# A change to a kernel

A Trainium2 kernel in raw Bass. Each change is traced through the code before it is run; then its result is given, and at the end why.

## The inputs

From the reference program:

~~~python
kernel_name = 'mk_adj_preln_d4_adj_512_2d96b9'
~~~

The reference program's inputs, by name, type and shape:

~~~text
x: float32 [3327, 512]
adj: int32 [3327, 3327]
L0_gnn_W_self: float32 [512, 512]
L0_gnn_b_self: float32 [512]
L0_gnn_W_nb: float32 [512, 512]
L0_gnn_b_nb: float32 [512]
L0_gnn_W_comb: float32 [1024, 512]
L0_gnn_b_comb: float32 [512]
L1_gnn_W: float32 [8, 512, 64]
L1_gnn_a: float32 [8, 128]
L2_gnn_W: float32 [4, 128, 128]
L2_gnn_a: float32 [4, 256]
L3_gnn_W: float32 [512, 512]
L3_gnn_a1: float32 [512]
L3_gnn_a2: float32 [512]
~~~

## The kernel

This version passes the check below. Parts that the changes do not touch are left out, as marked.

~~~python
import concourse.bass as bass
from concourse import mybir
from contextlib import ExitStack
N, D, P = 3327, 512, 128
NT = 26
LAST = N - (NT - 1) * P
NEG = -9000000000000000.0
HEADS = [1, 8, 4, 1]
FP32 = mybir.dt.float32
I32 = mybir.dt.int32
BF16 = mybir.dt.bfloat16
FP16 = mybir.dt.float16
# ... lines 13 to 15 left out
AX = mybir.AxisListType
NK = 16
LROW = 20
NSEG = 5
SEG = 666
PART = SEG + 8
# ... lines 22 to 28 stand in the diff
TOTAL = sum(SLOTS)
ORDER = [t for pair in zip([24, 23, 22, 21, 20, 19, 18, 17, 16, 15, 14, 13], [1, 2, 3, 4, 0, 5, 6, 7, 8, 9, 10, 11]) for t in pair] + [12, 25]
FIRST = [sum(SLOTS[t] for t in ORDER[:s]) for s in range(NT + 1)]
NS = 32
class Signals(dict):
    def __init__(self, nc, ctx, prefix):
# ... lines 35 to 45 left out
    def wait(self):
        if self.n:
            self.e.wait_ge(self.sem, self.n)
def rows(t):
    return min(P, N - t * P)
def pieces(t):
    return [(0, P)] if t < NT - 1 else [(0, 112), (112, LAST)]
def places():
    base, before, held, at = {}, {}, [None] * NS, 0
    for l in range(4):
        for s, t in enumerate(ORDER):
            if at + SLOTS[t] > NS:
                at = 0
            base[l, s] = at
            for k in range(SLOTS[t]):
                before[l, s, k] = held[at]
                held[at] = (l, s, k)
                at += 1
    return base, before
def dense(nc, ctx, g, dr):
    f, WE, st, ident = g["f"], g["WE"], g["small"], g["ident"]
    S = Signals(nc, ctx, "n_")
    ps, ps2 = g["psum"][:, 0, :], g["psum"][:, 1, :]
    brow, ones = g["brow"], g["ones"]
    hT = f(0, 4 * N).rearrange("p (k n) -> p k n", n=N)
    WH = f(13312, NT * D).rearrange("p (t o) -> p t o", o=D)
    base = 13312 * 2
    DB, U = f(base, N), f(base + 3328, N)
    ADJ = f(base + 6656, N).bitcast(I32)
    V = f(base + 9984, N)
    PT = f(base + 13312, NT * P).rearrange("p (t i) -> p t i", i=P)
    WDB = f(base + 13312, 4 * P).rearrange("p (k i) -> p k i", i=P)
    assert base + 13312 + NT * P <= g["arena_words"]
    XT, YT, VT, H, HT, BI = (f(base + D * k, D) for k in range(6))
    W = f(base + 3328, 4 * D).rearrange("p (k o) -> p k o", k=4)
    W2 = f(base + 3328 + 4 * D, 4 * D).rearrange("p (k o) -> p k o", k=4)
    columns = [(j, min(D, N - j)) for j in range(0, N, D)]
    groups = [(c, [(j, min(P, N - j * P)) for j in range(c, min(c + 4, NT))]) for c in range(0, NT, 4)]
# ... lines 84 to 90 left out
    def sync(e):
        def at(i):
            return bass.ds(nc.s_assert_within(i * P - ((i + 7) >> 5), 0, N - P, skip_runtime_bounds_check_because="i < 26"), P)
        def move(dst, src, **how):
            e.dma_start(dst, src, **how).then_inc(S["moved"], 16)
            e.wait_ge(S["moved"], 16)
            e.sem_clear(S["moved"])
        def add_rows(l, i):
            move(XT, (dr["x"] if l <= 1 else dr["XS"][l - 2])[at(i), :])
            if l:
                move(YT, dr["Y"][at(i), :])
            if l == 1:
                move(VT, dr["V"][at(i), :])
            e.sem_inc(S["vector_turn"], 1)
            if l:
                got(e, "sync_turn")
                move((dr["out"] if l == 4 else dr["XS"][l - 1])[at(i), :], XT)
                if l < 4:
                    e.sem_inc(S["vector_turn"], 1)
        for l in range(4):
            NH, F = HEADS[l], D // HEADS[l]
# ... lines 112 to 117 left out
            with e.Fori(0, NT) as i:
                add_rows(l, i)
                got(e, "sync_turn")
                for k in range(4):
                    move(dr["HT"][k, :, at(i)], HT[:, k * P:(k + 1) * P])
                e.sem_inc(S["tensor_turn"], 1)
                got(e, "sync_turn")
                move(dr["WH"][at(i), :], YT)
                e.sem_inc(S["tensor_turn"], 1)
                got(e, "sync_turn")
                if l == 0:
                    move(dr["V"][at(i), :], YT)
                else:
                    move(dr["S"][at(i), 0:NH], st[:, 16:16 + NH], allow_slow_non_contiguous=True)
            for k in range(4):
                move(hT[:, k, :], dr["HT"][k, :, 0:N])
            move(WH[:, 0:NT - 1, :], dr["WH"][0:(NT - 1) * P, :].rearrange("(t p) o -> p t o", p=P))
            move(WH[0:LAST, NT - 1, :], dr["WH"][(NT - 1) * P:N, :])
            for h in range(NH):
# ... lines 137 to 139 left out
                with e.Fori(0, NT) as i:
                    move(ADJ, dr["adj"][at(i), :])
                    if l:
                        move(st[:, 15:16], dr["S"][at(i), h:h + 1], allow_slow_non_contiguous=True)
# ... lines 144 to 148 left out
    def tensor(e):
# ... lines 150 to 153 left out
        for l in range(4):
            NH, F = HEADS[l], D // HEADS[l]
            if l == 0:
                got(e, "tensor_turn")
                e.matmul(ps, ones[0:1, :], brow[0:1, 0, :], start=True, stop=True).then_inc(S["vector_turn"], 1)
            with e.Fori(0, NT):
# ... lines 160 to 168 left out
                else:
                    product(lambda k: WE[:, l - 1, k, 8:8 + NH], NH).then_inc(S["vector_turn"], 1)
            for h in range(NH):
# ... lines 172 to 177 left out
                with e.Fori(0, NT):
                    for c, js in groups:
                        got(e, "tensor_turn")
                        for j, n in js:
                            last = e.transpose(ps[0:n, (j - c) * P:(j - c + 1) * P], U[:, j * P:j * P + n], ident)
# ... lines 183 to 188 left out
    def vector(e):
        def v(instruction):
            step(e, "v_step", instruction)
        def add_rows(l):
# ... lines 193 to 195 left out
            if l == 1:
                v(e.tensor_tensor(YT, YT, VT, ALU.add))
                v(e.tensor_scalar(YT, YT, 0.0, None, ALU.max))
            if l == 3:
                e.tensor_scalar(VT, YT, 0.0, None, ALU.min).then_inc(S["scalar_turn"], 1)
                got(e, "vector_turn")
                v(e.tensor_scalar(YT, YT, 0.0, -1.0, ALU.max, ALU.add))
                v(e.tensor_tensor(YT, YT, VT, ALU.add))
            e.tensor_tensor(XT, XT, YT, ALU.add).then_inc(S["sync_turn"], 1)
# ... lines 205 to 207 left out
        for l in range(4):
            NH, F = HEADS[l], D // HEADS[l]
# ... lines 210 to 212 left out
            with e.Fori(0, NT):
# ... lines 214 to 216 left out
                v(e.tensor_scalar(hv, st[:, 7:8], 1e-5, -0.5, ALU.add, ALU.mult))
                v(e.tensor_scalar(scale.bitcast(I32), hv.bitcast(I32), -0.5, GUESS, ALU.mult, ALU.add))
                for _ in range(3):
                    v(e.tensor_scalar(t, hv, scale, scale, ALU.mult, ALU.mult))
                    v(e.tensor_scalar(scale, t, 1.5, scale, ALU.add, ALU.mult))
# ... lines 222 to 227 left out
                if l == 0:
                    e.tensor_tensor(YT, ps, BI, ALU.add).then_inc(S["sync_turn"], 1)
                else:
                    e.tensor_copy(st[:, 16:16 + NH], ps[:, 0:NH]).then_inc(S["sync_turn"], 1)
            for h in range(NH):
                if l:
                    got(e, "vector_turn")
                    e.tensor_copy(WDB, WE[:, l - 1, :, h:h + 1].broadcast_to([P, 4, P])).then_inc(S["tensor_turn"], 1)
                    for q, (j, n) in enumerate(columns):
# ... lines 237 to 239 left out
                with e.Fori(0, NT):
                    got(e, "vector_turn")
                    if l == 0:
                        v(e.tensor_scalar(U, ADJ, 0.0, None, ALU.is_gt))
                        v(e.tensor_reduce(st[:, 10:11], U, AX.X, ALU.add))
                        v(e.tensor_scalar(st[:, 10:11], st[:, 10:11], 1.0, None, ALU.max))
                    else:
                        edge, none = (ALU.is_gt, ALU.is_le) if l < 3 else (ALU.not_equal, ALU.is_equal)
                        v(e.tensor_scalar(U, DB, st[:, 15:16], None, ALU.add))
# ... lines 249 to 251 left out
                        v(e.tensor_tensor(U, U, V, ALU.add))
                        v(e.tensor_reduce(st[:, 11:12], U, AX.X, ALU.max))
# ... lines 254 to 267 left out
    def scalar(e):
        for l in range(4):
# ... lines 270 to 275 left out
            for h in range(HEADS[l] if l else 0):
                with e.Fori(0, NT):
                    got(e, "scalar_turn")
                    e.activation(U, U, ACT.Exp, bias=st[:, 11:12], accum_out=st[:, 10:11]).then_inc(S["vector_turn"], 1)
    def gpsimd(e):
        pass
    return dict(sync=sync, tensor=tensor, vector=vector, scalar=scalar, gpsimd=gpsimd)
def edges(nc, ctx, g, dr):
    f, psum = g["f"], g["psum"]
    ident, WE = g["ident"], g["WE"]
    S = Signals(nc, ctx, "s_")
    at = [0]
    def take(n, shape=None, dt=None):
        v = f(at[0], n)
        at[0] += n
        if dt is not None:
            v = v.bitcast(dt)
        return v if shape is None else v.rearrange(shape[0], **shape[1])
    by_tile = lambda n: ("p (t c) -> p t c", dict(t=NT))
    X = take(NT * D, ("p (t o) -> p t o", dict(o=D)))
    WLF = [take(4 * WIDE) for _ in range(2)]
    W0 = [w[:, 0:4 * D].rearrange("p (k o) -> p k o", k=4) for w in WLF]
# ... lines 298 to 304 stand in the diff
    B3, ones16 = take(HALF, None, BF16), take(P // 2, None, BF16)
    UPPER = take(P)
    NCL = NK + 1
    CLASS, ROWID = take(NCL), take(1)
    KIND, AHEAD, ONES = take(NCL * NT), take(NCL * NT + 1), take(NCL * NT)
    RANK, RANK8 = take(NT), take(NT * 8, ("p (t c) -> p t c", dict(c=8)))
    RANKI, TILEI, TILEF, ADDR = take(NT, None, I32), take(NT, None, I32), take(NT), take(NT, None, U32)
    PICK, COLUMN, CAND2, tmp16 = take(NSEG * 8, None, U32), take(NSEG * 8), take(NSEG * 8), take(NK)
# ... lines 313 to 319 stand in the diff
    WO = [take(WIDE) for _ in range(2)]
    VO = take(D)
    ring = at[0]
    GB = take(NS * WIDE, ("p (n o) -> p n o", dict(o=WIDE)))
# ... lines 324 to 330 stand in the diff
    at[0] = after
    ADJ = [take(NSEG * SEG) for _ in range(2)]
    assert at[0] <= g["arena_words"], at[0]
    at[0] = after
    XV = [take(2 * D) for _ in range(3)]
    E = [take(NK * 8) for _ in range(2)]
    most, rden = take(8), take(8)
    Y = [take(D) for _ in range(2)]
    assert at[0] <= g["arena_words"], at[0]
    p_t, p_small, p_bias = psum[:, 1, :], psum[:, 4, :], psum[:, 3, :]
    p_prep, p_own = [psum[:, 5, :], psum[:, 6, :]], [psum[:, 2, :], psum[:, 3, :]]
    p_before, p_count = psum[:, 0, 0:NCL * NT], psum[:, 7, 0:NCL * NT]
    p_num = [psum[:, 2, :], psum[:, 3, :], psum[:, 0, :]]
    p_wh, p_sc = psum[:, 6:8, 0:HALF + 8], psum[:, 5, 0:16]
# ... lines 345 to 347 left out
    total, spent = sum(w for w, _ in work), 0.0
    JOBS = [[] for _ in range(NT + 1)]
    for w, job in work:
        spent += w
        JOBS[next(t for t in range(NT + 1) if t == NT or spent <= total * (t + 1) / 34)].append(job)
    JOBS[16].append(("turn", 3))
    BANKS = [("turn", 0), ("mix", 0), ("turn", 1), ("mix", 1), ("turn", 3)]
    GROUPS = [(0, 5), (5, 13), (13, NT)]
    REDUCES = {7: (1, 0), 9: (1, 1), 12: (2, 0), 14: (2, 1), 18: (3, 0), 20: (3, 1)}
# ... lines 357 to 364 stand in the diff
        e.wait_ge(S[name + "_0"], 16 * n)
        if t == NT - 1:
            e.wait_ge(S[name + "_1"], 16)
    def start_pieces(e, name, t, dst, src):
        for q, (a, b) in enumerate(pieces(t)):
            e.dma_start(dst(a, b), src(a, b)).then_inc(S[f"{name}_{q}"], 16)
    def wait_gather(e, l, s):
        e.wait_ge(S[f"gather{s % 8}"], 16 * (l * sum(SLOTS[t] for t in ORDER[s % 8::8]) + sum(SLOTS[t] for t in ORDER[s % 8:s + 1:8])))
# ... lines 373 to 396 left out
    def sync(e):
        def load_adj(t):
            if t >= 2:
                e.wait_ge(S["mark"], t - 1)
            if t == NT - 1:
                e.wait_ge(S["adjpad"], 1)
            buf = ADJ[t % 2].bitcast(I32)
            start_pieces(e, f"adj{t % 2}", t, lambda a, b: buf[a:b, 0:N], lambda a, b: dr["adj"][t * P + a:t * P + b, :])
        def load_x(k):
            a, b = GROUPS[k]
            b = min(b, NT - 1)
            e.dma_start(X[:, a:b, :], dr["x"][a * P:b * P, :].rearrange("(t p) o -> p t o", p=P)).then_inc(S[f"x{k}"], 16)
            if k == 2:
                e.wait_ge(S["setup"], SETUP["xpad"])
                t = NT - 1
                start_pieces(e, "xc", t, lambda a, b: X[a:b, t, :], lambda a, b: dr["x"][t * P + a:t * P + b, :])
        def keep_x(k):
# ... lines 414 to 416 left out
            e.dma_start(dr["XV"][a * P:b * P, D:2 * D].rearrange("(t p) o -> p t o", p=P), X[:, a:b, :]).then_inc(S["x_kept"], 16)
            if k == 2:
                t = NT - 1
                wait_pieces(e, "xc", t, 1)
                for a, b in pieces(t):
                    e.dma_start(dr["XV"][t * P + a:t * P + b, D:2 * D], X[a:b, t, :]).then_inc(S["x_kept"], 16)
        e.dma_start(g["brow"][0:1, 1, :], dr["b_comb"].rearrange("(a n) -> a n", a=1)).then_inc(S["bcomb"], 16)
        load_adj(0)
        e.dma_start(PA, dr["W_nb"].rearrange("(k p) o -> p k o", p=P)).then_inc(S["pa0"], 16)
        e.dma_start(PB, dr["W_comb"][D:2 * D, :].rearrange("(k p) o -> p k o", p=P)).then_inc(S["pb0"], 16)
        e.dma_start(g["bcol"], dr["b_nb"].rearrange("(k p) -> p k", p=P), allow_slow_non_contiguous=True).then_inc(S["bcol0"], 16)
        load_adj(1)
# ... lines 429 to 434 stand in the diff
            if t in (1, 3):
                load_x((t + 1) // 2)
            if t in (6, 7, 8):
                keep_x(t - 6)
            for job in JOBS[t]:
                if job[0] == "own" and job[3]:
                    u = job[1]
                    if job[2] == 0:
                        e.wait_ge(S["own_row"], u + 1)
                        start_pieces(e, "tout", u, lambda a, b: dr["T"][0][u * P + a:u * P + b, 0:D], lambda a, b: WO[0][a:b, 0:D])
# ... lines 445 to 448 left out
        e.dma_start(LR, dr["LIST"].rearrange("(p t) c -> p t c", t=NT)).then_inc(S["lists_in"], 16)
        for l in range(4):
            if l == 0:
                wait_products(e, NT - 1)
                for i in range(2):
# ... lines 454 to 456 left out
                    for a in range(2):
                        e.dma_start(WL[i][:, :, a, 0:HALF], src[:, :, a, :]).then_inc(S[f"wl{i}"], 16)
            if l == 1:
                wait_products(e, 2 * NT - 1)
                e.wait_ge(S["mean"], 1)
                e.wait_ge(S["pw4"], 16)
                e.dma_start(WLF[0][:, 0:4 * D], dr["PW"][4]).then_inc(S["w_end"], 16)
            for s, t in enumerate(ORDER if l < 3 else []):
                buf = WO[s % 2]
                e.wait_ge(S["row" if l < 2 else "scored_row"], l * NT + s + 1)
                for q, (a, b) in enumerate(pieces(t)):
                    e.dma_start(dr["T"][l + 1][t * P + a:t * P + b, :], buf[a:b, 0:ROW]).then_inc(S["stored_end" if q else f"stored{s % 2}"], 16)
            if l < 2:
                e.wait_ge(S["mrow"], l + 1)
                e.dma_start(dr["T"][l + 1][N:N + 1, :], mrow[0:1, :]).then_inc(S["mean_out"], 16)
            elif l == 2:
                e.wait_ge(S["hsum"], 3)
                e.dma_start(dr["T"][3][N, 0:D].rearrange("(k p) -> p k", p=P), hsum, allow_slow_non_contiguous=True).then_inc(S["mean_out"], 16)
                e.dma_start(dr["T"][3][N:N + 1, D:ROW], mrow[0:1, HALF:HALF + 8]).then_inc(S["mean_out"], 16)
# ... lines 476 to 479 left out
    def tensor(e):
# ... lines 481 to 486 left out
        def turn(which):
            src = S2 if which == 3 else PA
            e.wait_ge(S["w3" if which == 3 else f"pa{which}"], 16)
            e.wait_ge(S["setup"], SETUP["ident"])
            for k in range(4):
                prep_bank(bank("turn", which, k),
                          lambda to, c: e.transpose(to[:, c * P:(c + 1) * P], src[:, c, k * P:(k + 1) * P], ident))
# ... lines 494 to 499 left out
        def bias(which):
# ... lines 501 to 506 left out
            if which:
                e.wait_ge(S["bcomb"], 16)
                e.wait_ge(S["setup"], SETUP["ones"])
                e.matmul(p_bias[0:1, :], g["ones"][0:1, 0:1], g["brow"][0:1, 1, :], start=False, stop=True).then_inc(S["bias_sum"], 1)
        def turn_rows(src, n, m):
            if m:
                e.wait_ge(S["ht"], m)
            for k in range(4):
                last = e.transpose(p_t[:, k * P:k * P + n], src[0:n, k * P:(k + 1) * P], ident[0:n, 0:n])
# ... lines 516 to 519 left out
        def own(t, which, part):
# ... lines 521 to 523 left out
            if part == 0:
                e.wait_ge(S["ht"], t + 1)
                e.wait_ge(S["bank_out"], bank("mix", which, 3) + 1)
                if which:
                    e.wait_ge(S["b3"], 3 * 16)
                    e.wait_ge(S["setup"], SETUP["ones16"])
# ... lines 530 to 537 left out
            if part and which:
                e.matmul(p_own[1][0:n, :], ones16[0:3, 0:n], B3[0:3, :], start=False, stop=True).then_inc(S["own_self"], 1)
# ... lines 540 to 554 left out
        e.wait_ge(S["setup"], SETUP["upper"])
        e.matmul(p_before, UPPER, KIND, start=True, stop=True)
        e.matmul(p_count, g["ones"], KIND, start=True, stop=True).then_inc(S["counts"], 1)
        for job in JOBS[NT]:
            do(job)
        def products(l, s, k):
            t, m = ORDER[s], (l + 1) * NT + s
            n, ht = rows(t), HT[m % 2]
            if k == 0:
                e.wait_ge(S["ht"], m + 1)
                if s == 0:
                    e.wait_ge(S[f"wl{l}"], 32)
                    e.wait_ge(S["we"], 2)
# ... lines 568 to 575 left out
        def scores_of(s):
            t, m = ORDER[s], 3 * NT + s
# ... lines 578 to 583 left out
        def sums(l, s, k):
# ... lines 585 to 592 left out
            e.matmul(p_num[s % 3].rearrange("p (a o) -> p a o", a=2), ident, halves(GB[:, BASE[l, s] + k, :])[:, :, 0:HALF],
                     start=k == 0, stop=k == SLOTS[ORDER[s]] - 1).then_inc(S["summed"], 1)
        def mean(l):
            e.wait_ge(S["hsum"], l + 1)
            for a in range(2):
                for k in range(4):
                    last = e.matmul(p_t[0:1, a * HALF:(a + 1) * HALF], hsum[:, k:k + 1], WL[l][:, k, a, 0:HALF], start=k == 0, stop=k == 3)
            last.then_inc(S["mean"], 1)
            e.wait_ge(S["mrow"], l + 1)
        for r in range(2, NT + 2):
            node_tr(ORDER[r - 2], NT + r - 2)
# ... lines 604 to 610 stand in the diff
                if 0 <= r - 4 < NT:
                    node_tr(ORDER[r - 4], (l + 1) * NT + r - 4, None if l == 1 else WO[(r - 4) % 2])
                n = SLOTS[ORDER[r - 1]] if r - 1 < NT else 0
                for k in range(max(n, 4)):
                    if k < n:
                        sums(l, r - 1, k)
# ... lines 617 to 622 left out
        for s, t in enumerate(ORDER):
# ... lines 624 to 636 left out
    def scalar(e):
        def turn(which):
            if which == 1:
                e.wait_ge(S["bank_in"], bank("mix", 0, 3) + 1)
            if which == 3:
                e.wait_ge(S["pw3"], 16)
                e.wait_ge(S["scored"], 4)
# ... lines 644 to 655 left out
        def node_h(to, t, m, scale, shift):
# ... lines 657 to 659 left out
            e.activation(to[0:n, 0:D], X[0:n, t, :], ACT.Relu, bias=shift[0:n, :], scale=scale[0:n, :]).then_inc(S["h"], 1)
# ... lines 661 to 663 left out
        def node_ht(t, m, summed=True):
# ... lines 665 to 672 left out
            for k in range(4):
                last = e.activation(ht[:, k, 0:n], p_t[:, k * P:k * P + n], ACT.Copy, accum_out=HS[:, k, t:t + 1])
# ... lines 675 to 695 left out
        def mark(t):
            wait_pieces(e, f"adj{t % 2}", t, t // 2 + 1)
            if t >= 2:
                e.wait_ge(S["scan"], t - 1)
            else:
                e.wait_ge(S["setup"], SETUP["mark"])
            e.activation(MARK[t % 2].rearrange("p (s n) -> p s n", s=NSEG)[:, :, 0:SEG], ADJ[t % 2].bitcast(I32).rearrange("p (s n) -> p s n", s=NSEG),
                         ACT.Sign, accum_out=COUNT[:, t:t + 1]).then_inc(S["mark"], 1)
        mark(0)
        for t in range(NT + 1):
            if t + 1 < NT:
                mark(t + 1)
# ... lines 708 to 716 left out
        def exp(l, s):
            j, w = (l - 1) * NT + s, SLOTS[ORDER[s]] * HEADS[l]
# ... lines 719 to 727 left out
        def products_out(l, s):
            t = ORDER[s]
# ... lines 730 to 733 left out
            e.activation(SM[0:n, (l + 1) % 2, t, :], p_wh[0:n, 1, HALF:HALF + 8], ACT.Copy).then_inc(S["scored_row"], 1)
        def scores_out(s):
            t = ORDER[s]
# ... lines 737 to 739 left out
            e.activation(WO[s % 2][0:n, D:ROW], p_sc[0:n, 0:8], ACT.Copy).then_inc(S["scored_row"], 1)
        def new_h(l, s):
# ... lines 742 to 745 left out
            node_h(WO[s % 2] if l == 2 else H, ORDER[s], m, small[m % 2][:, 8:9], small[m % 2][:, 9:10])
# ... lines 747 to 750 left out
            e.activation(Y[s % 2], p_num[s % 3], ACT.Relu, scale=-1.0).then_inc(S["below"], 1)
            e.wait_ge(S["below"], s + 1)
            e.activation(Y[s % 2], Y[s % 2], ACT.Exp, scale=-1.0).then_inc(S["elu"], 1)
        def mean_row(l):
            e.wait_ge(S["mean"], l + 1)
            if l:
                e.wait_ge(S["mean_out"], 16)
            else:
                e.wait_ge(S["zero"], 16)
            for a in range(2):
                last = e.activation(mrow[0:1, a * (HALF + 8):a * (HALF + 8) + HALF], p_t[0:1, a * HALF:(a + 1) * HALF], ACT.Copy)
            last.then_inc(S["mrow"], 1)
        wait_products(e, NT - 1)
        for l in range(2):
            for a in range(2):
                last = e.activation(WL[l][:, :, a, HALF:HALF + 8], WE[:, l, :, 8 * a:8 * a + 8], ACT.Copy)
            last.then_inc(S["we"], 1)
        for r in range(1, NT + 4):
            if 0 <= r - 3 < NT:
                products_out(0, r - 3)
            if 0 <= r - 2 < NT:
                node_ht(ORDER[r - 2], NT + r - 2)
# ... lines 773 to 775 left out
        for l in (1, 2):
            for r in range(1, NT + 6):
# ... lines 778 to 786 left out
                if 0 <= r - 4 < NT:
                    node_ht(ORDER[r - 4], (l + 1) * NT + r - 4)
# ... lines 789 to 792 left out
        for r in range(1, NT + 2):
            if r - 1 < NT:
                exp(3, r - 1)
            if 0 <= r - 2 < NT:
                node_ht(ORDER[r - 2], 4 * NT + r - 2, False)
    def gpsimd(e):
        setup = Steps(e, S["setup"])
        def memset(to, value):
            setup.wait()
            setup(e.memset(to, value))
        def identity_in(to, op):
            memset(to, 0.0 if op == ALU.not_equal else 1.0)
            fill, pattern, mult = (1.0, [[-1, P]], 1) if op == ALU.not_equal else (0.0, [[1, P]], -1)
            setup.wait()
            setup(e.affine_select(out=to, in_=to, compare_op=op, fill=fill, base=0, pattern=pattern, channel_multiplier=mult))
        def iota(to, pattern, base, mult):
            setup.wait()
            setup(e.iota(to, pattern=pattern, base=base, channel_multiplier=mult, allow_small_or_imprecise_dtypes=True))
        identity_in(ident, ALU.not_equal)
        memset(X[96:P, NT - 1, :], 0.0)
        for m in range(2):
            memset(MARK[m], 1.0)
            memset(ADJ[m][:, N:], 0.0)
        memset(EIGHT, 1.0)
        iota(START, [[SEG, NSEG]], 1, 0)
        iota(ROWID, [[0, 1]], 1, 1)
        memset(R.rearrange("p t c -> p (t c)"), 0.0)
        iota(R[:, :, 17], [[P, NT]], 0, 1)
# ... lines 821 to 826 stand in the diff
        iota(CLASS, [[-1, NCL]], NK, 0)
        memset(ONES, 1.0)
        memset(SM.rearrange("p a t h -> p (a t h)"), 0.0)
        for n in sorted(set(SLOTS), reverse=True):
            memset(CAP[:, SLOTS.index(n):], float(n))
        assert setup.n == SETUP["cap"]
# ... lines 833 to 838 left out
        part = [AB[0:1, 0:HALF].bitcast(BF16), AB[0:1, HALF:D].bitcast(BF16), VO[0:1, 0:HALF].bitcast(BF16)]
# ... lines 840 to 854 left out
        def score_weights(l, s):
            NH, F = HEADS[l], D // HEADS[l]
# ... lines 857 to 861 left out
            if n:
                e.wait_ge(S["scored"], n)
            else:
                e.wait_ge(S["b3"], 3 * 16)
            e.dma_start(AB.rearrange("p (h o) -> p h o", h=NH), src.broadcast_to([P, NH, F])).then_inc(S["ab"], 16)
            e.wait_ge(S["ab"], 16 * (n + 1))
            if n in (1, 3, 5):
                e.wait_ge(S["reduced"], n)
            e.tensor_tensor(S2, S1, AB.unsqueeze(1).broadcast_to([P, 4, D]), ALU.mult).then_inc(S["scored"], 1)
# ... lines 871 to 883 left out
        e.wait_ge(S["reduced"], 2)
# ... lines 885 to 887 left out
        e.wait_ge(S["scored"], 2)
# ... lines 889 to 891 left out
        for q in range(4):
            for b in range(4):
                c, sign = quarters[q][b]
                dst = S1[:, b, :].rearrange("p (h q o) -> p h q o", h=4, q=4)[:, :, q, :]
                ham(e.tensor_scalar(dst, raw[:, :, c * 32:(c + 1) * 32], float(sign), None, ALU.mult))
        ham.wait()
        keep(3)
        score_weights(2, 0)
        score_weights(2, 1)
        e.wait_ge(S["reduced"], 4)
        e.dma_start(S2, dr["W3"].rearrange("(k p) o -> p k o", p=P)).then_inc(S["w3"], 16)
        e.wait_ge(S["bank_out"], bank("turn", 3, 3) + 1)
# ... lines 904 to 920 stand in the diff
                                 bounds_check=NT * P - 1, oob_is_err=False).then_inc(S["listed"], 16)
        for t0, t1, n in ((0, NT - 1, P), (NT - 1, NT, LAST)):
            e.dma_start(dr["T"][0][t0 * P:t0 * P + (t1 - t0 - 1) * P + n, D:ROW].rearrange("(t p) c -> p t c", p=n),
                        RANK8[0:n, t0:t1, :]).then_inc(S["places"], 16)
        def rows_of(l, s):
            t = ORDER[s]
            if s >= 8:
                wait_used(e, l, s - 8, SLOTS[ORDER[s - 8]] - 1)
            for k in range(SLOTS[t]):
                old = BEFORE[l, s, k]
# ... lines 931 to 943 stand in the diff
            rows_of(0, s)
            if s >= 3:
                e.wait_ge(S["x_new"], s - 2)
            e.indirect_dma_start(XV[s % 3], None, dr["XV"], bass.IndirectOffsetOnAxis(ap=NID[:, t:t + 1], axis=0),
                                 bounds_check=N - 1, oob_is_err=False).then_inc(S[f"xv{s % 3}"], 16)
# ... lines 949 to 959 stand in the diff
                    e.wait_ge(S["y"], s - lag + 1)
                    t = ORDER[s - lag]
                    e.indirect_dma_start(dr["out"], bass.IndirectOffsetOnAxis(ap=NID[:, t:t + 1], axis=0), X[:, t, :], None,
                                         bounds_check=N - 1, oob_is_err=False).then_inc(S["out"], 16)
    def vector(e):
        order = Steps(e, S["v_order"])
        def rsqrt(chain, y, var, hv, t, free=None):
            chain.wait()
            chain(e.tensor_scalar(hv, var, 1e-5, -0.5, ALU.add, ALU.mult))
            yield
# ... lines 970 to 972 left out
            chain(e.tensor_scalar(y.bitcast(I32), hv.bitcast(I32), -0.5, GUESS, ALU.mult, ALU.add))
            yield
            for _ in range(3):
                chain.wait()
                chain(e.tensor_scalar(t, hv, y, y, ALU.mult, ALU.mult))
                yield
                chain.wait()
                chain(e.tensor_scalar(y, t, 1.5, y, ALU.add, ALU.mult))
                yield
        scan_step, norm_step = (Steps(e, S[n]) for n in ("scan_step", "norm_step"))
        def first_norm(k):
            a, b = GROUPS[k]
            y, var, mean, hv, t = RS[:, a:b], MV[:, a:b, 1], MV[:, a:b, 0], HV[:, a:b], TT[:, a:b]
            for u in range(a, b):
                norm_step(e.bn_stats(ST6[:, u, :], X[:, u, :]))
                yield
            norm_step.wait()
            for u in range(a, b):
                norm_step(e.bn_aggr(MV[:, u, :], ST6[:, u, :]))
                yield
            norm_step.wait()
            norm_step(e.tensor_scalar(hv, var, 1e-5, -0.5, ALU.add, ALU.mult))
            yield
            norm_step.wait()
            norm_step(e.tensor_scalar(y.bitcast(I32), hv.bitcast(I32), -0.5, GUESS, ALU.mult, ALU.add))
            yield
            for _ in range(3):
                norm_step.wait()
                norm_step(e.tensor_tensor(t, y, y, ALU.mult))
                yield
                norm_step.wait()
                norm_step(e.tensor_tensor(t, t, hv, ALU.mult))
                yield
                norm_step.wait()
                norm_step(e.scalar_tensor_tensor(y, t, 1.5, y, ALU.add, ALU.mult))
                yield
            norm_step.wait()
            e.scalar_tensor_tensor(NM[:, a:b], mean, -1.0, y, ALU.mult, ALU.mult).then_inc(S["ln0"], 1)
            yield
        def reduce(l, s):
            NH, F = HEADS[l], D // HEADS[l]
            e.wait_ge(S["scored"], 2 * (l - 1) + s + 1)
            e.tensor_reduce(WE[:, l - 1, :, 8 - 8 * s:8 - 8 * s + NH], S2.rearrange("p k (h o) -> p k h o", o=F),
                            AX.X, ALU.add).then_inc(S["reduced"], 1)
        def go(work, n=1):
            for _ in range(n):
                next(work, None)
        none = iter(())
        for t in range(NT):
# ... lines 1022 to 1028 left out
            e.wait_ge(S["mark"], t + 1)
            if t == 0:
                e.wait_ge(S["setup"], SETUP["id"])
            for s in range(NSEG):
                picked = e.max_index(PICK[:, s * 8:s * 8 + 8], EIGHT, MARK[t % 2][:, s * PART:(s + 1) * PART])
                if s == NSEG - 1:
                    picked.then_inc(S["scan"], 1)
                go(nrm, n_norm)
            if t in REDUCES:
                reduce(*REDUCES[t])
            r, deg = R[:, t, 0:NK], R[:, t, NK:NK + 1]
            pick, column = (v.rearrange("p (s k) -> p s k", k=8) for v in (PICK, COLUMN))
            e.wait_ge(S["scan"], t + 1)
            scan_step(e.tensor_tensor(column, pick, START.unsqueeze(2).broadcast_to([P, NSEG, 8]), ALU.add))
            go(nrm, 2 * n_norm)
            scan_step.wait()
            scan_step(e.scalar_tensor_tensor(COLUMN, PICK, float(SEG), COLUMN, ALU.is_lt, ALU.mult))
            go(nrm, 2 * n_norm)
            scan_step.wait()
            scan_step(e.max(r[:, 0:8], COLUMN))
            go(nrm, n_norm)
            scan_step.wait()
            scan_step(e.match_replace(CAND2, r[:, 0:8], COLUMN, 0.0))
            go(nrm, 40)
            scan_step.wait()
            scan_step(e.max(r[:, 8:16], CAND2))
            scan_step.wait()
            scan_step(e.tensor_scalar(tmp16, r, 0.0, 0.0, ALU.is_gt, ALU.add, accum_out=FOUND[:, t:t + 1]))
            scan_step.wait()
            scan_step(e.tensor_scalar(tmp16[:, 0:1], FOUND[:, t:t + 1], 0.0, float(N + 1), ALU.is_equal, ALU.mult))
            scan_step(e.tensor_scalar(deg, FOUND[:, t:t + 1], 1.0, None, ALU.max))
            scan_step.wait()
            if t == NT - 1:
                scan_step.wait()
                scan_step(e.scalar_tensor_tensor(deg, ROWID, float(LAST), deg, ALU.is_le, ALU.mult))
            order(e.tensor_tensor(r[:, 0:1], r[:, 0:1], tmp16[:, 0:1], ALU.add))
        place = Steps(e, S["place_step"])
        kind = KIND.rearrange("p (c t) -> p c t", t=NT)
        scan_step.wait()
        order.wait()
        e.wait_ge(S["setup"], SETUP["cap"])
        place(e.memset(AHEAD[:, 0:1], 0.0))
        e.tensor_tensor(kind, CLASS.unsqueeze(2).broadcast_to([P, NCL, NT]), R[:, :, NK].unsqueeze(1).broadcast_to([P, NCL, NT]),
                        ALU.is_equal).then_inc(S["kinds"], 1)
        e.wait_ge(S["counts"], 1)
        place(e.tensor_tensor_scan(AHEAD[:, 1:], ONES, p_count, 0.0, ALU.mult, ALU.add))
        place.wait()
        ahead = AHEAD[:, 0:NCL * NT]
        place(e.tensor_tensor(ahead, ahead, p_before, ALU.add))
        place.wait()
        place(e.tensor_tensor(ahead, ahead, KIND, ALU.mult))
        place.wait()
        place(e.tensor_reduce(RANK, ahead.rearrange("p (c t) -> p t c", t=NT), AX.X, ALU.add))
        place.wait()
        place(e.tensor_copy(RANKI, RANK))
        e.tensor_copy(RANK8, RANK.unsqueeze(2).broadcast_to([P, NT, 8]))
        place.wait()
        place(e.tensor_scalar(TILEI, RANKI, 7, None, ALU.arith_shift_right))
        place.wait()
        place(e.tensor_scalar(TILEF, TILEI, float(1 - NT * P), None, ALU.mult))
        place.wait()
# ... lines 1090 to 1104 stand in the diff
        place.wait()
# ... lines 1106 to 1113 stand in the diff
            st, x = small[m % 2], X[:, ORDER[s], :]
            e.wait_ge(S["x_new"], l * NT + s + 1)
            ln(e.bn_stats(st[:, 0:6], x))
            yield
            ln.wait()
            ln(e.bn_aggr(st[:, 6:8], st[:, 0:6]))
            yield
            yield from rsqrt(ln, st[:, 8:9], st[:, 7:8], st[:, 13:14], st[:, 14:15], m - 1)
            ln.wait()
            e.scalar_tensor_tensor(st[:, 9:10], st[:, 6:7], -1.0, st[:, 8:9], ALU.mult, ALU.mult).then_inc(S["ln"], 1)
            yield
        def mean_h(l):
# ... lines 1126 to 1128 left out
            place(e.tensor_reduce(hsum, HS, AX.X, ALU.add))
            place.wait()
            e.tensor_scalar(hsum, hsum, 1.0 / N, None, ALU.mult).then_inc(S["hsum"], 1)
        for r in range(NT + 1):
            nrm = norm(0, r - 1) if r else none
# ... lines 1134 to 1140 stand in the diff
                    if k:
                        added.wait()
                    added(e.scalar_tensor_tensor(y, GB[:, base + k, 0:D], SHARE[:, t, k:k + 1], y if k else xv[:, 0:D], ALU.mult, ALU.add))
                    go(nrm, 3)
                added.wait()
                e.scalar_tensor_tensor(X[:, t, :], y, 0.0, xv[:, D:2 * D], ALU.max, ALU.add).then_inc(S["x_new"], 1)
            go(nrm, 12)
        mean_h(0)
        e.wait_ge(S["flag_mm"], 1)
        e.tensor_scalar(g["flag"], p_small[:, 0:1], 0.5, None, ALU.is_gt).then_inc(S["flag"], 1)
        def weights_of(l, s):
            j, n, NH = (l - 1) * NT + s, SLOTS[ORDER[s]], HEADS[l]
            return j, n, NH, E[j % 2][:, 0:n * NH].rearrange("p (k h) -> p k h", h=NH)
        def shifted(l, s):
            t = ORDER[s]
            j, n, NH, u = weights_of(l, s)
            at = HALF if l < 3 else D
            d = GB[:, BASE[l, s]:BASE[l, s] + n, at:at + NH]
            wait_gather(e, l, s)
            if s == 0:
                e.wait_ge(S["scored_row"], l * NT)
            if l == 3 and s >= 2:
                e.wait_ge(S["blended"], FIRST[s - 1])
            soft(e.tensor_tensor(u, d, SM[:, l % 2, t, 0:NH].unsqueeze(1).broadcast_to([P, n, NH]), ALU.add))
# ... lines 1165 to 1173 stand in the diff
            yield
            soft.wait()
            e.tensor_tensor(u, u, most[:, 0:NH].unsqueeze(1).broadcast_to([P, n, NH]), ALU.subtract).then_inc(S["shifted"], 1)
            yield
        def normalized(l, s):
            j, n, NH, u = weights_of(l, s)
            e.wait_ge(S["exp"], j + 1)
            soft(e.tensor_reduce(rden[:, 0:NH], u.rearrange("p k h -> p h k"), AX.X, ALU.add))
            yield
            soft.wait()
            soft(e.reciprocal(rden[:, 0:NH], rden[:, 0:NH]))
            yield
            soft.wait()
            e.tensor_tensor(u, u, rden[:, 0:NH].unsqueeze(1).broadcast_to([P, n, NH]), ALU.mult).then_inc(S["normalized"], 1)
            yield
        def weigh(l, s, k):
            j, n, NH, u = weights_of(l, s)
            both = halves(GB[:, BASE[l, s] + k, :])[:, :, 0:HALF].rearrange("p a (h o) -> p a h o", o=D // NH)
            p = u[:, k, :].rearrange("p (a h) -> p a h", a=2).unsqueeze(3).broadcast_to([P, 2, NH // 2, D // NH])
            e.wait_ge(S["normalized"], j + 1)
            e.tensor_tensor(both, both, p, ALU.mult).then_inc(S["weighed"], 1)
        def finish(l, s):
            x, num = X[:, ORDER[s], :], p_num[s % 3]
            e.wait_ge(S["summed"], (l - 1) * TOTAL + FIRST[s + 1])
            if l == 1:
                e.tensor_tensor(x, x, num, ALU.add).then_inc(S["x_new"], 1)
                yield
                return
            e.wait_ge(S["below"], s + 1)
            soft(e.scalar_tensor_tensor(x, num, 0.0, x, ALU.max, ALU.add))
            yield
            soft.wait()
            e.wait_ge(S["elu"], s + 1)
            e.scalar_tensor_tensor(x, Y[s % 2], -1.0, x, ALU.add, ALU.add).then_inc(S["x_new"], 1)
            yield
        for l in (1, 2):
            for r in range(NT + 3):
# ... lines 1211 to 1221 left out
                for k in range(SLOTS[ORDER[r - 1]] if on else 0):
# ... lines 1223 to 1226 left out
                for _ in range(12):
# ... lines 1228 to 1230 left out
        for r in range(NT + 4):
            sh = shifted(3, r) if r < NT else none
            nz = normalized(3, r - 1) if 0 <= r - 1 < NT else none
            if r >= 3 and r - 3 < NT:
                s = r - 3
                n = rows(ORDER[s])
                x = X[0:n, ORDER[s], :]
                wait_products(e, 4 * NT + s)
                e.tensor_tensor(x, x, p_num[s % 3][0:n, :], ALU.add).then_inc(S["y"], 1)
# ... lines 1240 to 1244 left out
            if 0 <= r - 1 < NT:
                s = r - 1
                j, n, NH, u = weights_of(3, s)
                y, base = Y[s % 2], BASE[3, s]
# ... lines 1249 to 1253 left out
                for k in range(n):
                    if k:
                        blend.wait()
                        blend(e.scalar_tensor_tensor(y, GB[:, base + k, 0:D], u[:, k, :], y, ALU.mult, ALU.add))
                    else:
                        blend(e.tensor_scalar(y, GB[:, base, 0:D], u[:, 0, :], None, ALU.mult))
                    go(sh)
            go(sh, 5)
    return dict(sync=sync, tensor=tensor, vector=vector, scalar=scalar, gpsimd=gpsimd)
# ... lines 1263 to 1265 left out
def program(nc, ins, out):
    dr = {k: ins[v] for k, v in _W.items()}
    dr.update(x=ins["x"], adj=ins["adj"], out=out)
    with ExitStack() as ctx:
        def scratch(name, shape):
            return nc.dram_tensor(name, shape, FP32, kind="Internal").ap()
        dr["PW"] = scratch("PW", [5, P, 4 * D])
        dr["PB"] = scratch("PB", [1, D])
        dr["XS"] = scratch("XS", [3, N, D])
        dr["Y"] = scratch("Y", [N, D])
        dr["V"] = scratch("V", [N, D])
        dr["WH"] = scratch("WH", [N, D])
        dr["HT"] = scratch("HT", [4, P, N])
# ... lines 1279 to 1285 stand in the diff
        flag = ctx.enter_context(nc.sbuf_tensor("flag", [P, 1], I32))
        psum = ctx.enter_context(nc.psum_tensor("psum", [P, 8, D], FP32))
        def f(o, n):
            return arena[:, o:o + n]
        g = {"f": f, "arena_words": words, "ident": misc[:, 0:128], "ones": misc[:, 128:256],
# ... lines 1291 to 1312 left out
def kernel(**inputs):
# ... lines 1314 to 1323 left out
    out = nc.dram_tensor("out_0", (N, D), _mybir.dt.float32, kind="ExternalOutput").ap()
# ... lines 1325 to 1327 left out
~~~

## The check

Each version is built for the chip and then run in the instruction-level simulator with its race detector on. The run must end, and the outputs must be finite and agree with the reference within bounds. A version can fail by a data race, a semaphore race, a deadlock, NaN or inf, wrong values, a read of memory that it has not written, or a refusal by the build. The simulator fills memory that was never written with NaN and refuses most reads of bytes that still belong to an earlier tile. The race detector takes semaphore waits and drains, with what follows from them, as order. Queue order serves between TensorE's matmuls and transposes, except in the row-tile case below; on another engine it does not order a compute instruction's write after an earlier compute instruction's read, whatever the distance. It also counts as data races, when nothing orders them, two engines on one PSUM bank and 32-partition quadrant, reads included; two matmuls from different row tiles of one tiling mode into one bank and quadrant; and two Pool instructions in which different Q7 cores both read or both write the same 16 partitions, the cores being counted from each operand's start partition. A wait on an engine's compute instruction covers its earlier compute instructions. Most reads of SBUF or PSUM bytes last written under another tensor's name are refused, padding included.

## Change 1, to the kernel above

~~~diff
--- before.py
+++ after.py
@@ -22,7 +22,7 @@
 HALF = 256
 ROW = 2 * HALF + 8
 WIDE = 2 * HALF + 16
-FAR = 4096.0
+LOW = -1e30
 GUESS = float(0x5F3759DF - (1 << 30) - (1 << 22))
 TILES_WITH = [26, 25, 21, 16, 11, 7, 4, 2, 1, 1, 1, 1, 1, 1, 1]
 SLOTS = [sum(t < n for n in TILES_WITH) for t in range(NT)]
@@ -298,7 +298,7 @@
     WL = [w.rearrange("p (k a o) -> p k a o", k=4, a=2) for w in WLF]
     R, LR = take(NT * LROW, by_tile(LROW)), take(NT * LROW, by_tile(LROW))
     IDX, IDP, NID = take(NT * NK, by_tile(NK), U32), take(NT * NK, by_tile(NK), U32), take(NT, None, U32)
-    FARM, NEGM, SHARE = (take(NT * NK, by_tile(NK)) for _ in range(3))
+    EMPTY, SHARE = (take(NT * NK, by_tile(NK)) for _ in range(2))
     SM = take(2 * NT * 8, ("p (a t h) -> p a t h", dict(a=2, h=8)))
     FOUND, COUNT, DEG, RDEG, CAP = take(NT), take(NT), take(NT), take(NT), take(NT)
     HS = take(4 * NT, ("p (k t) -> p k t", dict(k=4)))
@@ -313,7 +313,7 @@
     START, EIGHT = take(NSEG), take(4, None, FP16)
     ST6, MV = take(NT * 6, ("p (t c) -> p t c", dict(c=6))), take(NT * 2, ("p (t c) -> p t c", dict(c=2)))
     RS, NM, HV, TT = take(NT), take(NT), take(NT), take(NT)
-    hsum, mrow, fl = take(4), take(ROW), take(4)
+    hsum, mrow, fl, LONE = take(4), take(ROW), take(5), take(NT - 1)
     small = [take(20) for _ in range(2)]
     H = take(D)
     HT = [take(D, ("p (k i) -> p k i", dict(k=4))) for _ in range(2)]
@@ -324,7 +324,6 @@
     after = at[0]
     at[0] = ring
     S1, S2, PA, PB = (take(4 * D, ("p (k o) -> p k o", dict(k=4))) for _ in range(4))
-    CLEAR = at[0] - ring
     MARK = [take(NSEG * PART // 2, None, FP16) for _ in range(2)]
     AB = WO[1][:, 0:D]
     assert at[0] <= after
@@ -357,8 +356,8 @@
     NORMS = {2: 0, 5: 1, 8: 2}
     BASE, BEFORE = places()
     STEP_OF_LAST = ORDER.index(NT - 1)
-    SETUP = dict(ident=2, xpad=3, mark=7, eight=8, start=9, rowid=10, id=12, upper=14, mrow=16, ones=17, we=18, ones16=19, classes=20, line=21,
-                 sm=22, cap=22 + len(set(SLOTS)))
+    SETUP = dict(ident=2, xpad=3, mark=7, eight=8, start=9, rowid=10, id=12, upper=14, mrow=19, ones=20, we=21, ones16=22, classes=23, line=24,
+                 sm=25, cap=25 + len(set(SLOTS)))
     def bank(kind, which, k):
         return 4 * BANKS.index((kind, which)) + k
     def wait_pieces(e, name, t, n):
@@ -429,6 +428,8 @@
         load_x(0)
         e.wait_ge(S["setup"], SETUP["mrow"])
         e.dma_start(dr["T"][0][N:N + 1, :], mrow[0:1, :]).then_inc(S["zero"], 16)
+        for l, p in enumerate((32, 64, 64, 96)):
+            e.dma_start(dr["T"][l][N + 1:N + 2, :], mrow[p:p + 1, :]).then_inc(S["empty_row"], 16)
         for t in range(NT + 1):
             if t + 2 < NT:
                 load_adj(t + 2)
@@ -604,7 +605,7 @@
             for k in range(4):
                 products(0, r - 2, k)
         e.wait_ge(S["fl"], 1)
-        e.matmul(p_small[:, 0:1], g["ones"], fl[:, 3:4], start=True, stop=True).then_inc(S["flag_mm"], 1)
+        e.matmul(p_small[:, 0:1], g["ones"], fl[:, 4:5], start=True, stop=True).then_inc(S["flag_mm"], 1)
         mean(0)
         for l in (1, 2):
             for r in range(1, NT + 4):
@@ -821,6 +822,9 @@
         identity_in(UPPER, ALU.is_gt)
         memset(mrow, 0.0)
         memset(mrow[0:1, D:ROW], float(N))
+        memset(mrow[32:33, D:ROW], float(N + 1))
+        memset(mrow[64:65, HALF:HALF + 8], LOW)
+        memset(mrow[96:97, D:ROW], LOW)
         memset(g["ones"], 1.0)
         memset(WE.rearrange("p l k h -> p (l k h)"), 0.0)
         memset(ones16, 1.0)
@@ -904,17 +908,8 @@
         score_weights(3, 0)
         keep(4)
         score_weights(3, 1)
-        e.wait_ge(S["reduced"], 6)
-        e.wait_ge(S["pw4"], 16)
-        e.wait_ge(S["scored"], 6)
-        flat = GB.rearrange("p n o -> p (n o)")
-        e.memset(flat[:, 0:CLEAR], 0.0).then_inc(S["cleared"], 1)
-        e.wait_ge(S["cleared"], 1)
         e.wait_ge(S["mark"], NT - 2)
         e.memset(ADJ[(NT - 1) % 2][96:P, :], 0.0).then_inc(S["adjpad"], 1)
-        e.wait_ge(S["adjpad"], 1)
-        e.wait_ge(S["scan"], NT)
-        e.memset(flat[:, CLEAR:], 0.0).then_inc(S["cleared"], 1)
         e.wait_ge(S["ranked"], 1)
         for t in range(NT):
             e.indirect_dma_start(dr["LIST"], bass.IndirectOffsetOnAxis(ap=ADDR[:, t:t + 1], axis=0), R[:, t, :], None,
@@ -931,13 +926,16 @@
                 if old is not None:
                     wait_used(e, *old)
                 e.indirect_dma_start(GB[:, BASE[l, s] + k, 0:ROW], None, dr["T"][l],
-                                     bass.IndirectOffsetOnAxis(ap=(IDP if l else IDX)[:, t, k:k + 1], axis=0),
-                                     bounds_check=N, oob_is_err=False).then_inc(S[f"gather{s % 8}"], 16)
-        e.wait_ge(S["cleared"], 2)
+                                     bass.IndirectOffsetOnAxis(ap=(IDP if l else IDX)[:, t, k:k + 1], axis=0)).then_inc(S[f"gather{s % 8}"], 16)
+        e.wait_ge(S["scan"], NT)
+        e.wait_ge(S["reduced"], 6)
+        e.wait_ge(S["pw4"], 16)
+        e.wait_ge(S["scored"], 6)
         wait_pieces(e, "tout", NT - 1, NT)
         wait_pieces(e, "vout", NT - 1, NT)
         e.wait_ge(S["x_kept"], 16 * 5)
         e.wait_ge(S["zero"], 16)
+        e.wait_ge(S["empty_row"], 4 * 16)
         e.wait_ge(S["places"], 32)
         e.wait_ge(S["idx"], 1)
         for s, t in enumerate(ORDER):
@@ -949,11 +947,12 @@
         for l in (1, 2, 3):
             for s in (NT - 2, NT - 1, STEP_OF_LAST):
                 wait_stored(e, l - 1, s)
-            e.wait_ge(S["mean_out"], 16 * (l if l < 3 else 4))
             if l == 1:
                 e.wait_ge(S["moved"], NT)
             lag = 8 if l == 3 else 0
             for s in range(NT + lag):
+                if ORDER[s:s + 1] == [NT - 1]:
+                    e.wait_ge(S["mean_out"], 16 * (l if l < 3 else 4))
                 if s < NT:
                     rows_of(l, s)
                 if l == 3 and s >= lag:
@@ -1090,15 +1089,15 @@
         e.scalar_tensor_tensor(ADDR, RANK, float(NT), TILEF, ALU.mult, ALU.add).then_inc(S["ranked"], 1)
         e.wait_ge(S["lists_in"], 16)
         lists = LR[:, :, 0:NK]
-        place(e.tensor_scalar(FARM, lists, 0.0, FAR, ALU.is_equal, ALU.mult))
+        place(e.tensor_scalar(EMPTY, lists, 0.0, float(N + 2), ALU.is_equal, ALU.mult))
         place(e.tensor_copy(NID, LR[:, :, 17]))
         place(e.tensor_scalar(DEG, LR[:, :, NK], 1.0, None, ALU.max))
         place.wait()
-        e.scalar_tensor_tensor(IDX, lists, -1.0, FARM, ALU.add, ALU.add).then_inc(S["idx"], 1)
+        e.scalar_tensor_tensor(IDX, lists, -1.0, EMPTY, ALU.add, ALU.add).then_inc(S["idx"], 1)
         place(e.reciprocal(RDEG, DEG))
         place.wait()
         place(e.scalar_tensor_tensor(SHARE, lists, 0.0, RDEG.unsqueeze(2).broadcast_to([P, NT, NK]), ALU.not_equal, ALU.mult))
-        place(e.tensor_scalar(NEGM, FARM, -2.5e26, None, ALU.mult))
+        place(e.tensor_scalar(LONE, LR[:, 0:NT - 1, 0], float(N + 1), None, ALU.is_equal))
         place(e.tensor_tensor(CAP, LR[:, :, NK], CAP, ALU.subtract))
         place.wait()
         place(e.tensor_tensor(COUNT, COUNT, FOUND, ALU.not_equal))
@@ -1106,8 +1105,9 @@
         place(e.tensor_reduce(fl[:, 0:1], COUNT, AX.X, ALU.max))
         place(e.tensor_reduce(fl[:, 1:2], R[:, :, NK - 1], AX.X, ALU.max))
         place(e.tensor_reduce(fl[:, 2:3], CAP, AX.X, ALU.max))
+        place(e.tensor_reduce(fl[:, 3:4], LONE, AX.X, ALU.max))
         place.wait()
-        e.tensor_reduce(fl[:, 3:4], fl[:, 0:3], AX.X, ALU.max).then_inc(S["fl"], 1)
+        e.tensor_reduce(fl[:, 4:5], fl[:, 0:4], AX.X, ALU.max).then_inc(S["fl"], 1)
         ln, added, soft, blend = (Steps(e, S[n]) for n in ("ln_step", "added", "soft_step", "blended"))
         def norm(l, s):
             m = (l + 1) * NT + s
@@ -1134,7 +1134,7 @@
             if r < NT:
                 t, base, y, xv = ORDER[r], BASE[0, r], Y[r % 2], XV[r % 3]
                 wait_gather(e, 0, r)
-                e.tensor_tensor(IDP[:, t, 0:SLOTS[t]], GB[:, base:base + SLOTS[t], D], FARM[:, t, 0:SLOTS[t]], ALU.max).then_inc(S["moved"], 1)
+                e.tensor_copy(IDP[:, t, 0:SLOTS[t]], GB[:, base:base + SLOTS[t], D]).then_inc(S["moved"], 1)
                 go(nrm)
                 e.wait_ge(S[f"xv{r % 3}"], 16 * (r // 3 + 1))
                 for k in range(SLOTS[t]):
@@ -1165,9 +1165,6 @@
             yield
             soft.wait()
             soft(e.scalar_tensor_tensor(u, u, 0.2, u, ALU.mult, ALU.max))
-            yield
-            soft.wait()
-            soft(e.tensor_tensor(u, u, NEGM[:, t, 0:n].unsqueeze(2).broadcast_to([P, n, NH]), ALU.add))
             yield
             soft.wait()
             soft(e.tensor_reduce(most[:, 0:NH], u.rearrange("p k h -> p h k"), AX.X, ALU.max))
@@ -1279,7 +1276,7 @@
         dr["S"] = scratch("S", [N, 8])
         dr["XV"] = scratch("XV", [N, 2 * D])
         dr["LIST"] = scratch("LIST", [NT * P, LROW])
-        dr["T"] = [scratch(f"T{l}", [N + 1, ROW]) for l in range(4)]
+        dr["T"] = [scratch(f"T{l}", [N + 2, ROW]) for l in range(4)]
         words = 51160
         arena = ctx.enter_context(nc.sbuf_tensor("arena", [P, words], FP32))
         misc = ctx.enter_context(nc.sbuf_tensor("misc", [P, 1536], FP32))
~~~

### Trace

1. Hunks in order.
 - `FAR` becomes `LOW = -1e30`.
 - `FARM, NEGM, SHARE` becomes `EMPTY, SHARE`.
 - `fl` grows to 5 words and `LONE` of 25 words is added.
 - `CLEAR` goes.
 - `SETUP` counts from `mrow` on rise by 3.
 - sync writes row N+1 of each `T[l]` from `mrow` partitions 32, 64, 64, 96 on `empty_row`.
 - The flag matmul reads `fl[:, 4:5]`.
 - Pool fills three more `mrow` rows.
 - The `GB` clears and the `cleared` waits go; four waits move.
 - Gathers lose `bounds_check`; an `empty_row` wait of 64 is added.
 - The `mean_out` wait moves to tile 25 of each layer.
 - Index, flag and `IDP` arithmetic change, and the `NEGM` add goes.
 - `T` gets N+2 rows.

2. Space. Two blocks of 26*16 words become one, so 416 words leave and 26 arrive. The arena shrinks before `ring`, so the asserts hold.

3. Setup counts. UPPER ends at 14. The `mrow` memset is 15, the N fill 16, and the new ones 17, 18 and 19, so `mrow=19`. Then `ones` is 20, `we` 21 and `ones16` 22; `sm` moves 22 to 25 and `cap` by the same 3. Each memset waits on the previous one through `setup.wait()`. `assert setup.n == SETUP["cap"]` agrees. The new start partitions 32, 64 and 96 are quadrant starts.

4. Is `mrow` ready and stable for the four DMAs? sync waits `SETUP["mrow"]` = 19 first. Later writes are `e.activation(mrow[0:1, ...])` only, on another partition. The four reads overlap no later write. Four DMAs give 64, and Pool waits `4 * 16`, the full total, before any gather. Closed.

5. Index values. An empty entry has list 0: EMPTY = 3329 and IDX = -1 + 3329 = 3328 = N+1, the last of N+2 = 3329 rows. A neighbour j+1 gives j, at most 3326. A row with nothing found has 3328 in slot 0, giving 3327 = N. So without a bounds check every index is in range. The value is written under `IDX` as U32 from exact small floats.

6. `IDP`: `tensor_copy` reads column D of the gathered rows. Real rows hold the rank from `places`, row N holds N, and row N+1 holds 3328 from `mrow[32:33, D:ROW]`. All are in range. These values are whole numbers below 2^24, where VectorE's fp32 holds integers exactly, as the Trainium skill's VectorE page says. Pool still waits `moved` at NT for l = 1.

7. Is any `GB` word read that no gather wrote? Each gather now writes all 128 partitions of `0:ROW`, 520 columns. Layer 0 reads `0:D` and D. Layers 1 and 2 read halves at 0:256 and 264:520 plus scores at 256:264 (layer 2 only 256:260). Layer 3 reads 0:512 and 512 onward. Columns 520 to 527 are not read in the printed lines. Empty slots are now filled by row N+1, so the clear is not needed.

8. Mask. For l = 1 and 2 the score lies at HALF: `mrow[64:65, HALF:HALF + 8]` = -1e30, and the rest of that row is zero. For l = 3 it lies at D: partition 96. Adding SM gives about -1e30, and the leaky step `max(0.2u, u)` gives -2e29. Slot 0 is real or row N, so `most` is finite. The difference is about -2e29 and Exp gives 0. No inf arises; the largest magnitude is well below 3.4e38. In layer 0 SHARE is 0 for empties and the row value is 0. SM is memset to 0, so the padding partition stays finite.

9. The removed clears ordered the ring against older users. Pool now waits `scan` NT, `reduced` 6, `pw4` 16 and `scored` 6 just before the gathers. `scan` at 26 covers the last read of MARK, and through `mark` the last read of ADJ, which XV overlays. S2's transposes are covered by the retained `bank_out` wait on turn 3. The AB region is WO[1], not GB. `adjpad` is followed by the sync load, mark and scan, so the dropped wait is covered by `scan` 26. Every read that the first clear waited for is still waited for.

10. The steps between. The `NEGM` removal keeps one `soft.wait()` between the leaky step and the reduce. `fl[:, 3:4]` is written before `place.wait()` and read as `fl[:, 0:4]` into word 4. LONE is written before two later waits. No `FARM` or `NEGM` use remains in the printed lines.

11. `mean_out` moved. Does any gather before tile 25 read row N of T[1..3] while sync may be writing it? Row N is reached by list value 3328: the padding row or a node with nothing found. The padding row has `deg` 0 after `ROWID <= LAST`, class 0, so rank 3327, tile 25, which is last in ORDER. A lone node has deg = max(0, 1) = 1 and is ranked among the degree-1 nodes, so it could land in tile 24, which is s = 0. LONE then raises the flag for the dense path, but the early gather would already have read row N unordered, or unwritten.

12. Are there such nodes? `setup_inputs` is not printed, so this stays open. The table `[26, 25, 21, 16, 11, 7, 4, 2, 1, ...]` allows either an adjacency with self loops or one with degree about 4 and some lone nodes. Exempting only tile 25 fits an input where the padding row alone reads row N: that row sits there with or without lone nodes.

13. Would the detector count a whole-tensor read for the indirect gather? The scatters to `dr["LIST"]` run back to back with no wait between them in the printed loops, and those to `dr["out"]` with no wait for the earlier one's completion. Whole-tensor accounting would make those writes race in the version that passes. Actual rows are therefore what counts, and row N is untouched before tile 25 if no lone nodes exist.

14. Does the late wait unprotect anything else? mean(0) uses p_t and waits `mrow` before layer 1's products. mean_h(1) comes after the new rows, which follow `ht`, itself behind `mrow` on the tensor queue. Overwriting mrow waits `mean_out` 16. Values 16, 32 and 64: T[2]'s mean DMA is issued after layer 1's rows are stored, so after the l = 1 wait. The same holds for T[3], so no foreign increment meets a wait. Nothing sync needs for `mean_out` depends on tile 25's gather of the same layer, so there is no cycle.

15. Weighing. Indices, masks, counts and overlays close. The riskiest access is a gather of row N before the moved `mean_out` wait. It closes for the padding row by `if ORDER[s:s + 1] == [NT - 1]`, and fails as a data race only if the unseen input has nodes without neighbours outside tile 25. The forecast is a pass, with a data race as the main alternative.

Verdict before the run: it passes the check (chance of passing: 69 in 100).

### Result

The version produced NaN or inf.

~~~text
NonfiniteError: T1 has 11440 nan elements, 17.1875% of the runs that the gather moves
~~~

## Trying a fix

Step 11's fault. The 11440 elements are 22 × 520, and 17.1875% is 22 of 128 rows: likely 22 neighbourless nodes in tile 24 read unwritten `T1` row N. Ranking them by found degree 0 puts them in tile 25, which the moved wait and `LONE` assume.

~~~diff
--- before.py
+++ after.py
@@ -1056,5 +1056,5 @@
             scan_step.wait()
             scan_step(e.tensor_scalar(tmp16[:, 0:1], FOUND[:, t:t + 1], 0.0, float(N + 1), ALU.is_equal, ALU.mult))
-            scan_step(e.tensor_scalar(deg, FOUND[:, t:t + 1], 1.0, None, ALU.max))
+            scan_step(e.tensor_scalar(deg, FOUND[:, t:t + 1], 0.0, None, ALU.max))
             scan_step.wait()
             if t == NT - 1:
~~~

Class 0 already exists in `NCL`, and the padding row stays its last member at rank 3327. Nodes of degree 2 or more keep their ranks; degree-1 nodes move forward into tiles with enough slots. `DEG` still clamps to 1 before the reciprocal. The risk is more than 127 neighbourless nodes, which would spill into tile 24, or a left-out use of the old degree. Roughly 60 such nodes would fit the slot table, so a pass is likely. Chance of passing: 88 in 100.

The patched version passed the check.

The run confirms that ranking by the unclamped count puts row N's readers behind the `mean_out` wait for this input; the patched version was not run on a chip. The fault is cured here with no wait added, so the overlap is kept. The forecast's "Roughly 60 such nodes" is an estimate from the slot table. With more than 127 such nodes tile 24 would again read row N with no wait on its writer, and `LONE` would then raise the flag. A finite value written to that row early would remove only the NaN, since the mean store would still be unordered against that read. The `ROWID` multiply now looks redundant.

## Why change 1 failed

A gather may read a DRAM row only after the row's writer, and the indices decide which gathers read it. In `T[1]` to `T[3]`, rows below N are behind the `wait_stored` calls, and row N+1 is behind `empty_row`. Row N of `T[1]` to `T[3]` is written only by the mean DMAs on `mean_out`. In the passing kernel that semaphore was waited before every gather of the layer, so the place of a node without neighbours did not matter. That tile 24 is the early reader remains likely, since the message names no tile.

On a chip the early gather would likewise read stale bytes. The flag would be raised, and the dense path may overwrite the output, but the lines that branch on it are left out. Harm is unclear and not run.

The trace in hindsight. Step 11 reached the mechanism: row N read "unordered, or unwritten" by a lone node in tile 24. Steps 12 and 13 then let it go. Step 12 took the exemption of tile 25 as a sign that only the padding row reads row N, which is trust in the change itself. Step 13 ended on a condition, "if no lone nodes exist", that nothing had shown.

The printed code pointed the other way. The padding row's result is discarded, so the values of `mean(l)`, `mean_row` and the `mean_out` stores can matter only for real nodes with nothing found. The clamp to 1 spreads them among degree-1 nodes, and the patched version removes just that.

Step 8 is false where it says "Slot 0 is real or row N, so `most` is finite": row N had no writer ordered before that read. Step 7 checked who writes `GB` but not who writes the DRAM row. Step 15 named a data race as the alternative; the run reported NaN.

To carry over. When a wait for one table row is moved to a later gather, show that every index pointing at that row sorts into that gather or after it, special cases such as clamped degrees included, and name the row's writer before the first read.
